# A change to a kernel

A Trainium2 kernel in Tile for eight cores. Each change is traced through the code before it is run; then its result is given, and at the end why.

## The inputs

From the reference program:

~~~python
kernel_name = 'mk_recurrent_d2_jaxref_r8_69b37c'
~~~

The reference program's inputs, by name, type and shape, before any split over the cores:

~~~text
L0_attn_x: bfloat16 [8, 512, 128]
L0_attn_Wq: bfloat16 [128, 128]
L0_attn_bq: bfloat16 [128]
L0_attn_Wk: bfloat16 [128, 128]
L0_attn_bk: bfloat16 [128]
L0_attn_Wv: bfloat16 [128, 128]
L0_attn_bv: bfloat16 [128]
L0_ffn_gate: bfloat16 [128, 8]
L0_ffn_W1: bfloat16 [8, 128, 256]
L0_ffn_b1: bfloat16 [8, 256]
L0_ffn_W2: bfloat16 [8, 256, 128]
L0_ffn_b2: bfloat16 [8, 128]
L1_attn_norm_w: bfloat16 [128]
L1_attn_in_proj_w: bfloat16 [512, 128]
L1_attn_conv_w: bfloat16 [256, 4]
L1_attn_conv_b: bfloat16 [256]
L1_attn_x_proj_w: bfloat16 [40, 256]
L1_attn_dt_proj_w: bfloat16 [256, 8]
L1_attn_dt_proj_b: bfloat16 [256]
L1_attn_A_log: bfloat16 [256, 16]
L1_attn_D: bfloat16 [256]
L1_attn_out_proj_w: bfloat16 [128, 256]
L1_ffn_centroids: bfloat16 [8, 128]
L1_ffn_gamma: bfloat16 [8, 128]
L1_ffn_beta: bfloat16 [8, 128]
L1_ffn_W1: bfloat16 [8, 512, 128]
L1_ffn_b1: bfloat16 [8, 512]
L1_ffn_W2: bfloat16 [8, 128, 512]
L1_ffn_b2: bfloat16 [8, 128]
~~~

## The kernel

This version passes the check below.

~~~python
import concourse.bass as bass
from concourse import mybir
from concourse.masks import make_identity
from contextlib import ExitStack
F32 = mybir.dt.float32
BF = mybir.dt.bfloat16
HF = mybir.dt.float16
AF = mybir.ActivationFunctionType
OP = mybir.AluOpType
AX = mybir.AxisListType
EPS = 1e-5
NEG = -1.0e30
T, D, TB = 512, 128, 4
E0, H0 = 8, 256
E1, F1 = 8, 512
DI, NS = 256, 16
def input_shard_spec():
    return {"L0_attn_x": (("core_a", "core_b", "hbm"), None, None)}
def kernel(tc, ins, outs):
    nc = tc.nc
    V, S, G, PE, SP = nc.vector, nc.scalar, nc.gpsimd, nc.tensor, nc.sync
    out = outs[0]
    with ExitStack() as ctx:
        cst = ctx.enter_context(tc.tile_pool(name="cst", bufs=1))
        wk = ctx.enter_context(tc.tile_pool(name="wk", bufs=1))
        rot = ctx.enter_context(tc.tile_pool(name="rot", bufs=4))
        pp = ctx.enter_context(tc.tile_pool(name="pp", bufs=1, space=bass.MemoryType.PSUM))
        flip, solo = [0], [False]
        def ps(name, tag=None, shape=(128, 512), dt=F32):
            if tag is None:
                flip[0] += 1
                tag = "pa" if solo[0] or flip[0] % 2 else "pb"
            bufs = {"pa": 3, "pb": 3, "acc": 2}[tag]
            return pp.tile(list(shape), dt, name=name, tag=tag, bufs=bufs)
        def sb(shape, dt, name, tag=None):
            return wk.tile(shape, dt, name=name, tag=tag or name)
        def con(shape, dt, name):
            return cst.tile(shape, dt, name=name)
        def mm(o, a, b, start=True, stop=True):
            PE.matmul(o, lhsT=a, rhs=b, start=start, stop=stop, skip_group_check=True)
        ctx.enter_context(tc.manual_schedule())
        S.preload_act_table_set("exp_and_others")
        wrm = con([128, T], BF, "wrm")
        V.memset(wrm[:], 0.0)
        def zpad(n, name, eng=V):
            t = con([128, n], BF, name)
            eng.memset(t[:], 0.0)
            return t
        vecs = zpad(128, "vecs")
        b20 = zpad(128, "b20")
        bvr = zpad(128, "bvr")
        idb = con([128, 128], BF, "idb")
        make_identity(nc, idb[:])
        cgb = zpad(128, "cgb")
        xpn = zpad(DI, "xpn")
        cbr = zpad(DI, "cbr")
        b11 = zpad(F1, "b11")
        b21 = zpad(128, "b21")
        nhalf = con([128, 4], F32, "nhalf")
        V.memset(nhalf[:], -0.5)
        xb = sb([128, TB, D], BF, "xb")
        gateb, wq, wkk, wv = con([128, E0], BF, "gateb"), con([128, 128], BF, "wq"), con([128, 128], BF, "wkk"), con([128, 128], BF, "wv")
        bqc = con([128, 1], BF, "bqc")
        w10 = con([128, E0, H0], BF, "w10")
        w20 = con([128, E0, 2, 128], BF, "w20")
        winp = con([128, 4, 128], BF, "winp")
        cwb = con([128, 2, 4], BF, "cwb")
        wout = con([128, DI], BF, "wout")
        dtp = con([128, 2, 8], BF, "dtp")
        alog = con([128, 2, NS], BF, "alog")
        w11t = con([128, 1, E1 * F1], BF, "w11t")
        w21t = con([128, 4, E1 * 128], BF, "w21t")
        SP.dma_start(out=xb[:].rearrange("p (h q) d -> p h (q d)", h=2), in_=ins["L0_attn_x"][0, :, :].rearrange("(h p q) d -> p h (q d)", h=2, q=2))
        S.dma_start(out=gateb[:], in_=ins["L0_ffn_gate"][:, :])
        SP.dma_start(out=wkk[:], in_=ins["L0_attn_Wk"][:, :])
        S.dma_start(out=wq[:], in_=ins["L0_attn_Wq"][:, :])
        S.dma_start(out=bqc[:], in_=ins["L0_attn_bq"][:].rearrange("(h o) -> h o", o=1))
        S.dma_start(out=wv[:], in_=ins["L0_attn_Wv"][:, :])
        G.dma_start(out=vecs[0:16, :], in_=ins["L0_ffn_b1"][:, :].rearrange("e (j h) -> (e j) h", h=128))
        G.dma_start(out=vecs[16:17, :], in_=ins["L1_attn_norm_w"][:].rearrange("(o h) -> o h", o=1))
        G.dma_start(out=vecs[17:19, :], in_=ins["L1_attn_dt_proj_b"][:].rearrange("(o h) -> o h", o=2))
        G.dma_start(out=vecs[19:21, :], in_=ins["L1_attn_D"][:].rearrange("(o h) -> o h", o=2))
        for q in range(2):
            SP.dma_start(out=w10[:, q * 4:q * 4 + 4, :], in_=ins["L0_ffn_W1"][q * 4:q * 4 + 4, :, :].rearrange("e d h -> d e h"))
        ones = con([128, T], BF, "ones")
        V.memset(ones[:], 1.0)
        SP.dma_start(out=bvr[0:1, :], in_=ins["L0_attn_bv"][:].rearrange("(o h) -> o h", o=1))
        SP.dma_start(out=cwb[:], in_=ins["L1_attn_conv_w"][:, :].rearrange("(i e) k -> e i k", e=128))
        SP.dma_start(out=cgb[0:8, :], in_=ins["L1_ffn_centroids"][:, :])
        SP.dma_start(out=cgb[8:16, :], in_=ins["L1_ffn_gamma"][:, :])
        SP.dma_start(out=cgb[16:24, :], in_=ins["L1_ffn_beta"][:, :])
        SP.dma_start(out=xpn[0:40, :], in_=ins["L1_attn_x_proj_w"][:, :])
        SP.dma_start(out=winp[:], in_=ins["L1_attn_in_proj_w"][:, :].rearrange("(i e) d -> e i d", e=128))
        SP.dma_start(out=dtp[:], in_=ins["L1_attn_dt_proj_w"][:, :].rearrange("(i e) k -> e i k", e=128))
        SP.dma_start(out=b20[0:8, :], in_=ins["L0_ffn_b2"][:, :])
        for q in range(2):
            SP.dma_start(out=w20[:, q * 4:q * 4 + 4, :, :], in_=ins["L0_ffn_W2"][q * 4:q * 4 + 4, :, :].rearrange("e (j h) d -> h e j d", h=128))
        SP.dma_start(out=wout[:], in_=ins["L1_attn_out_proj_w"][:, :])
        SP.dma_start(out=alog[:], in_=ins["L1_attn_A_log"][:, :].rearrange("(i e) k -> e i k", e=128))
        SP.dma_start(out=cbr[0:1, :], in_=ins["L1_attn_conv_b"][:].rearrange("(o h) -> o h", o=1))
        SP.dma_start(out=b11[0:8, :], in_=ins["L1_ffn_b1"][:, :])
        SP.dma_start(out=b21[0:8, :], in_=ins["L1_ffn_b2"][:, :])
        SP.dma_start_transpose(out=w11t[:], in_=ins["L1_ffn_W1"][:, :, :].rearrange("e f d -> (e f) d"))
        SP.dma_start_transpose(out=w21t[:], in_=ins["L1_ffn_W2"][:, :, :].rearrange("e d f -> (e d) f"))
        idh = con([128, 128], HF, "idh")
        G.tensor_copy(idh[:], idb[:])
        def warm(n, N=512):
            p = ps("pwarm", "pa" if solo[0] else "acc")
            for _ in range(n):
                mm(p[:, 0:N], wrm[:, 0:128], wrm[:, 0:N])
        warm(5)
        def stats(dst, src, nm, tbs):
            st = sb([128, len(tbs), 6], F32, nm + "st%d" % tbs[0])
            for k, t in enumerate(tbs):
                V.bn_stats(st[:, k, :], src[:, t, :])
            for k, t in enumerate(tbs):
                V.bn_aggr(dst[:, t, :], st[:, k, :])
        mv0 = sb([128, TB, 2], F32, "mv0")
        stats(mv0, xb, "l0", range(TB))
        r0 = sb([128, TB], F32, "r0")
        ve0 = sb([128, TB], F32, "ve0")
        V.tensor_scalar(ve0[:], mv0[:, :, 1], EPS, None, op0=OP.add)
        G.tensor_tensor(r0[:], ve0[:], nhalf[:], op=OP.pow)
        negi = con([128, 128], BF, "negi")
        G.tensor_scalar(negi[:], idb[:], NEG, 1.0, op0=OP.mult, op1=OP.mult)
        id2 = con([128, 128, 2], HF, "id2")
        G.tensor_copy(id2[:], idb[:].unsqueeze(2).to_broadcast([128, 128, 2]))
        pxr = ps("pxr")
        for t in range(TB):
            mm(pxr[:, t * 128:(t + 1) * 128], xb[:, t, :], idb[:])
        warm(3, 256)
        xtr = sb([128, T], BF, "xtr")
        S.copy(xtr[:], pxr[:])
        xn = sb([128, TB, D], HF, "xn")
        for t in range(TB):
            V.tensor_scalar(xn[:, t, :], xb[:, t, :], mv0[:, t, 0:1], r0[:, t:t + 1], op0=OP.subtract, op1=OP.mult)
        plg = ps("plg")
        for t in range(TB):
            mm(plg[:, t * 8:t * 8 + 8], xtr[:, t * 128:(t + 1) * 128], gateb[:])
        mm(plg[:, 32:40], ones[:, 0:128], gateb[:])
        pm = ps("pm")
        mm(pm[:, 0:128], wq[:], wkk[:])
        mm(pm[:, 128:129], wkk[:], bqc[:])
        mqk = con([128, 128], HF, "mqk")
        S.mul(mqk[:], pm[:, 0:128], 1.0 / 128)
        ccol = con([128, 1], F32, "ccol")
        S.mul(ccol[:], pm[:, 128:129], 1.0 / 128)
        warm(4, 256)
        pxt = ps("pxt")
        for t in range(TB):
            mm(pxt[:, t * 128:(t + 1) * 128], xn[:, t, :], idh[:])
        xnt = sb([128, T], HF, "xnt")
        S.copy(xnt[:, 0:256], pxt[:, 0:256])
        V.tensor_copy(xnt[:, 256:512], pxt[:, 256:512])
        pm2 = ps("pm2")
        mm(pm2[:, 256:384], wv[:], idb[:])
        mm(pm2[:, 384:512], vecs[:], idb[:])
        vcol = con([128, 24], F32, "vcol")
        V.tensor_copy(vcol[:], pm2[:, 384:408])
        wvt = con([128, 128], HF, "wvt")
        S.copy(wvt[:], pm2[:, 256:384])
        def b3(a):
            return a.unsqueeze(2).to_broadcast([128, TB, 8])
        def gating():
            lg = sb([128, TB, 8], F32, "lg")
            V.tensor_tensor(lg[:], plg[:, 32:40].unsqueeze(1).to_broadcast([128, TB, 8]), b3(mv0[:, :, 0]), op=OP.mult)
            V.tensor_tensor(lg[:], plg[:, 0:32].rearrange("p (t e) -> p t e", e=8), lg[:], op=OP.subtract)
            m1 = sb([128, TB], F32, "m1")
            V.tensor_reduce(m1[:], lg[:], axis=AX.X, op=OP.max)
            dl = sb([128, TB, 8], F32, "dl")
            V.tensor_tensor(dl[:], lg[:], b3(m1[:]), op=OP.subtract)
            V.tensor_tensor(dl[:], dl[:], b3(r0[:]), op=OP.mult)
            ex0 = sb([128, TB, 8], F32, "ex0")
            S.activation(ex0[:], dl[:], AF.Exp)
            eq = sb([128, TB, 8], F32, "eq")
            V.tensor_scalar(eq[:], dl[:], 0.0, NEG, op0=OP.is_ge, op1=OP.mult)
            V.tensor_tensor(eq[:], eq[:], dl[:], op=OP.add)
            m2 = sb([128, TB], F32, "m2")
            V.tensor_reduce(m2[:], eq[:], axis=AX.X, op=OP.max)
            mk = sb([128, TB, 8], F32, "mk")
            V.tensor_tensor(mk[:], dl[:], b3(m2[:]), op=OP.is_ge)
            yield
            V.tensor_tensor(mk[:], mk[:], ex0[:], op=OP.mult)
            ssum = sb([128, TB], F32, "ssum")
            V.tensor_reduce(ssum[:], mk[:], axis=AX.X, op=OP.add)
            zsum = sb([128, TB], F32, "zsum")
            V.tensor_reduce(zsum[:], ex0[:], axis=AX.X, op=OP.add)
            V.scalar_tensor_tensor(ssum[:], zsum[:], 1e-12, ssum[:], op0=OP.mult, op1=OP.max)
            V.reciprocal(ssum[:], ssum[:])
            V.tensor_tensor(wgt[:], mk[:], b3(ssum[:]), op=OP.mult)
            V.tensor_copy(wgp[:, :, 0:8], wgt[:])
            yield
        wgt = sb([128, TB, 8], F32, "wgt")
        wgp = sb([128, TB, 128], HF, "wgp")
        G.memset(wgp[:], 0.0)
        ohp = sb([128, TB, 128], HF, "ohp")
        amp = sb([128, TB, 128], HF, "amp")
        G.memset(ohp[:], 0.0)
        G.memset(amp[:], 0.0)
        cdg = con([128, 2, 4, 128], BF, "cdg")
        cw32 = con([128, 2, 4], F32, "cw32")
        G.tensor_copy(cw32[:], cwb[:])
        for i in range(2):
            for k in range(4):
                G.tensor_scalar(cdg[:, i, k, :], idb[:], cw32[:, i, k:k + 1], 1.0, op0=OP.mult, op1=OP.mult)
        ddg = con([128, 2, 128], HF, "ddg")
        for i in range(2):
            G.tensor_scalar(ddg[:, i, :], idb[:], vcol[:, 19 + i:20 + i], 0.5, op0=OP.mult, op1=OP.mult)
        cvw = con([128, 2, 4, 128], HF, "cvw")
        zw, wot = con([128, 2, 128], HF, "zw"), con([128, 2, 128], HF, "wot")
        xpt = con([128, 2, 128], HF, "xpt")
        dtpt = con([128, DI], BF, "dtpt")
        cgt = con([128, 24], F32, "cgt")
        centh = con([128, 8], BF, "centh")
        wdt = con([128, 2, DI], HF, "wdt")
        dtpp = con([128, 2, 128], BF, "dtpp")
        G.memset(dtpp[:], 0.0)
        G.tensor_copy(dtpp[:, :, 0:8], dtp[:])
        xpz = con([128, DI], BF, "xpz")
        G.memset(xpz[:], 0.0)
        G.tensor_copy(xpz[0:8, :], xpn[0:8, :])
        G.memset(xpt[:], 0.0)
        def prep1():
            for i in range(2):
                p = ps("pcw")
                mm(p[:], winp[:, i, :], cdg[:, i, :, :].rearrange("p k d -> p (k d)"))
                V.tensor_scalar(cvw[:, i, :, :].rearrange("p k d -> p (k d)"), p[:], vcol[:, 16:17], None, op0=OP.mult)
        def prep2():
            p = ps("pzw")
            for i in range(2):
                mm(p[:, i * 128:(i + 1) * 128], winp[:, 2 + i, :], idb[:])
                mm(p[:, 256 + i * 128:384 + i * 128], wout[:, i * 128:(i + 1) * 128], idb[:])
            S.mul(zw[:].rearrange("p i d -> p (i d)"), p[:, 0:256], vcol[:, 16:17])
            S.mul(wot[:].rearrange("p i d -> p (i d)"), p[:, 256:512], 0.5)
            p = ps("pxp")
            for i in range(2):
                mm(p[:, i * 128:(i + 1) * 128], xpn[:, i * 128:(i + 1) * 128], idb[:])
                mm(p[:, 256 + i * 128:384 + i * 128], dtpp[:, i, :], idb[:])
            S.copy(dtpt[:], p[:, 256:512])
            S.mul(xpt[:, :, 0:40], p[:, 0:256].rearrange("p (i d) -> p i d", d=128)[:, :, 0:40], 0.5)
        def prep3():
            p = ps("pwd")
            for i in range(2):
                mm(p[:, i * 256:(i + 1) * 256], xpz[:, i * 128:(i + 1) * 128], dtpt[:])
            S.mul(wdt[:].rearrange("p i d -> p (i d)"), p[:], 0.5)
        def prep0():
            p = ps("pcg")
            mm(p[:, 0:128], cgb[:], idb[:])
            V.tensor_copy(cgt[:], p[:, 0:24])
        nega = con([128, 2, NS], F32, "nega")
        a0 = sb([128, E0, 2, T], HF, "a0", "big")
        l1n = [0]
        DV = (6, 8, 9, 11, 12, 14)
        def l1(n, dve=()):
            for _ in range(n):
                k = l1n[0]
                l1n[0] += 1
                e, j = k // 2, k % 2
                p = ps("pu0")
                mm(p[:], w10[:, e, j * 128:(j + 1) * 128], xnt[:])
                bcol = vcol[:, k:k + 1]
                if k in dve:
                    V.tensor_scalar(a0[:, e, j, :], p[:], bcol, 0.0, op0=OP.add, op1=OP.max)
                else:
                    S.activation(a0[:, e, j, :], p[:], AF.Relu, bias=bcol)
        warm(3, 256)
        pg = ps("pg")
        mm(pg[:], mqk[:], xnt[:])
        gT = sb([128, T], HF, "gT")
        S.activation(gT[:], pg[:], AF.Identity, bias=ccol[:])
        gt = gating()
        next(gt)
        l1(2)
        nmx = sb([128, TB], BF, "nmx")
        for lb in range(TB):
            sl = slice(lb * 128, (lb + 1) * 128)
            p = ps("psc")
            mm(p[:], gT[:, sl], xnt[:], True, False)
            mm(p[:, sl], idb[:], negi[:], False, True)
            V.tensor_reduce(nmx[:, lb:lb + 1], p[:], axis=AX.X, op=OP.max, negate=True)
        pvv = ps("pvv")
        for t in range(TB):
            sl = slice(t * 128, (t + 1) * 128)
            mm(pvv[:, sl], xnt[:, sl], wvt[:], True, False)
            mm(pvv[:, sl], ones[:, 0:128], bvr[:], False, True)
        v1 = sb([128, TB, 129], HF, "v1")
        G.memset(v1[:, :, 128:129], 1.0)
        S.copy(v1[:, :, 0:128], pvv[:].rearrange("p (t d) -> p t d", d=128))
        prep0()
        G.tensor_copy(centh[:], cgt[:, 0:8])
        w11g = con([128, E1, F1], HF, "w11g")
        bet8 = con([128, E1, 128], BF, "bet8")
        G.memset(bet8[:], 0.0)
        for e in range(E1):
            G.tensor_copy(bet8[:, e, e:e + 1], cgt[:, 16 + e:17 + e])
        b1f = con([128, F1], HF, "b1f")
        for e in range(E1):
            G.tensor_scalar(w11g[:, e, :], w11t[:, 0, e * F1:(e + 1) * F1], cgt[:, 8 + e:9 + e], 1.0, op0=OP.mult, op1=OP.mult)
        l1(3)
        next(gt)
        pt = sb([128, TB, T], HF, "pt", "pt")
        for mb in range(TB):
            sl = slice(mb * 128, (mb + 1) * 128)
            p = ps("pst")
            mm(p[:], xnt[:, sl], gT[:], True, False)
            mm(p[:, sl], idb[:], negi[:], False, False)
            for lb in range(TB):
                mm(p[:, lb * 128:(lb + 1) * 128], nmx[:, lb:lb + 1].to_broadcast([128, 128]), idb[:], False, lb == TB - 1)
            S.activation(pt[:, mb, :], p[:], AF.Exp)
            l1(2, DV)
        l1(3, DV)
        pwt = ps("pwt")
        for t in range(TB):
            mm(pwt[:, t * 128:(t + 1) * 128], wgp[:, t, :], idh[:])
        wgT = sb([128, T], HF, "wgT")
        S.copy(wgT[:], pwt[:])
        rs = sb([128, TB], F32, "rs")
        att = sb([128, TB, D], F32, "att")
        def att_out(k):
            if True:
                pk = ps("patt")
                for q in range(2):
                    lb = 2 * k + q
                    for mb in range(TB):
                        mm(pk[:, q * 129:(q + 1) * 129], pt[:, mb, lb * 128:(lb + 1) * 128], v1[:, mb, :], mb == 0, mb == TB - 1)
                pv3 = pk[:, 0:258].rearrange("p (t d) -> p t d", d=129)
                V.reciprocal(rs[:, 2 * k:2 * k + 2], pv3[:, :, 128])
                for q in range(2):
                    lb = 2 * k + q
                    V.tensor_scalar(att[:, lb, :], pv3[:, q, 0:128], rs[:, lb:lb + 1], 0.5, op0=OP.mult, op1=OP.mult)
        pmoe = ps("pmoe", "acc")
        x1 = sb([128, TB, D], F32, "x1")
        mv1 = sb([128, TB, 2], F32, "mv1")
        va = sb([128, TB], F32, "va")
        rr = sb([128, TB], F32, "rr")
        hn = sb([128, TB, D], HF, "hn")
        hnt = sb([128, T + 4], HF, "hnt")
        G.memset(hnt[:, 0:4], 0.0)
        hnr = hnt[:, 4:T + 4].rearrange("p (h c q) -> p h q c", h=2, q=2)
        th0 = sb([128, T], F32, "th0")
        pend = []
        def acc_flush(keep=0):
            while len(pend) > keep:
                t, hf, yw = pend.pop(0)
                sl = slice(t * 128, (t + 1) * 128)
                for e4 in range(4):
                    mm(pmoe[:, sl], idh[:], yw[:, e4, :], False, hf == 1 and e4 == 3)
        def moe0_tb(t, hook=None):
            sl = slice(t * 128, (t + 1) * 128)
            mm(pmoe[:, sl], wgT[:, sl], b20[:], t == 0, False)
            for hf in range(2):
                p = ps("py0")
                for e4 in range(4):
                    e = hf * 4 + e4
                    for j in range(2):
                        mm(p[:, e4 * 128:(e4 + 1) * 128], a0[:, e, j, sl], w20[:, e, j, :], j == 0, j == 1)
                acc_flush(1)
                if hook is not None and hf == 1:
                    hook()
                yw = rot.tile([128, 4, 128], HF, name="yw")
                if hf == 0:
                    V.tensor_tensor(yw[:], p[:].rearrange("p (e d) -> p e d", d=128),
                                    wgt[:, t, hf * 4:hf * 4 + 4].unsqueeze(2).to_broadcast([128, 4, 128]), op=OP.mult)
                else:
                    for e4 in range(4):
                        S.mul(yw[:, e4, :], p[:, e4 * 128:(e4 + 1) * 128], wgt[:, t, 4 + e4:5 + e4])
                pend.append((t, hf, yw))
        ve1 = sb([128, TB], F32, "ve1")
        rho = sb([128, TB], F32, "rho")
        xn1 = sb([128, TB, D], HF, "xn1")
        def x1_half(k):
            cs = slice(k * 256, (k + 1) * 256)
            ts = slice(2 * k, 2 * k + 2)
            S.activation(th0[:, cs], pmoe[:, cs], AF.Tanh, scale=0.5)
            xv = x1[:, ts, :].rearrange("p t d -> p (t d)")
            V.scalar_tensor_tensor(xv, th0[:, cs], 1.0, pmoe[:, cs], op0=OP.add, op1=OP.mult)
            V.tensor_tensor(xv, xv, att[:, ts, :].rearrange("p t d -> p (t d)"), op=OP.mult)
            V.tensor_tensor(xv, xv, xb[:, ts, :].rearrange("p t d -> p (t d)"), op=OP.add)
            stats(mv1, x1, "l1", [2 * k, 2 * k + 1])
            V.tensor_scalar(va[:, ts], mv1[:, ts, 1], 1.0 + EPS, EPS * EPS, op0=OP.mult, op1=OP.add)
            G.tensor_tensor(rr[:, ts], va[:, ts], nhalf[:, ts], op=OP.pow)
        def rho_both():
            G.tensor_scalar(ve1[:], mv1[:, :, 1], EPS, 1.0, op0=OP.add, op1=OP.mult)
            G.tensor_tensor(rho[:], ve1[:], nhalf[:], op=OP.pow)
            G.tensor_tensor(rho[:], rho[:], va[:], op=OP.mult)
            G.tensor_tensor(rho[:], rho[:], rr[:], op=OP.mult)
        def xn1_all():
            for t in range(TB):
                V.tensor_scalar(xn1[:, t, :], hn[:, t, :], rho[:, t:t + 1], None, op0=OP.mult)
        def hn_half(k):
            for t in (2 * k, 2 * k + 1):
                V.tensor_scalar(hn[:, t, :], x1[:, t, :], mv1[:, t, 0:1], rr[:, t:t + 1], op0=OP.subtract, op1=OP.mult)
        pht = [None]
        def ht_half(k):
            pht[0] = ps("pht")
            for t in (2 * k, 2 * k + 1):
                mm(pht[0][:, t * 128:(t + 1) * 128], hn[:, t, :], idh[:])
            S.copy(hnr[:, k, :, :], pht[0][:, k * 256:(k + 1) * 256].rearrange("p (b c) -> p b c", b=2))
        K = 256
        x1f = x1[:].rearrange("p t d -> p (t d)")
        xi, pdt, pcb, pzz, zth, cls, R = {}, {}, {}, {}, {}, {}, {}
        zs = sb([128, 2, T], HF, "zs")
        dlt = sb([128, 2, T], F32, "dlt")
        du = sb([128, 2, T], HF, "du")
        dut = sb([128, TB, DI], HF, "dut")
        bt = sb([128, 8, TB, 2], HF, "bt")
        bd = sb([128, 8, TB, 128, 2], HF, "bd", "big")
        crep = sb([128, NS, T], HF, "crep")
        mrep = sb([128, E1, T], HF, "mrep")
        oht = sb([128, T], HF, "oht")
        mx = sb([128, TB], F32, "mx")
        al = sb([128, TB], F32, "al")
        am = sb([128, TB, 8], F32, "am")
        amT = sb([128, T], HF, "amT")
        c40 = con([128, 1], F32, "c40")
        G.memset(c40[:], 40.0)
        def hs(k):
            return slice(k * K, (k + 1) * K)
        ths = {}
        def conv(k):
            xi[k] = sb([128, 2, K], HF, "xi%d" % k)
            for i in range(2):
                p = ps("pxi", "pb")
                for c in range(4):
                    mm(p[:, 0:K], cvw[:, i, c, :], hnt[:, 1 + c + k * K:1 + c + k * K + K], c == 0, False)
                mm(p[:, 0:K], cbr[:, i * 128:(i + 1) * 128], ones[:, 0:K], False, True)
                th = rot.tile([128, K], F32, name="th")
                S.activation(th[:], p[:, 0:K], AF.Tanh, scale=0.5)
                ths[k, i] = th, p
        def xi_v(k, i):
            th, p = ths[k, i]
            V.scalar_tensor_tensor(xi[k][:, i, :], th[:], 1.0, p[:, 0:K], op0=OP.add, op1=OP.mult)
        def chain_z():
            for k in range(2):
                p = ps("pz")
                for i in range(2):
                    mm(p[:, i * K:(i + 1) * K], zw[:, i, :], hnt[:, 4 + k * K:4 + k * K + K])
                zsb = rot.tile([128, 2 * K], HF, name="zsb", bufs=2)
                zr = rot.tile([128, 2 * K], F32, name="zr", bufs=2)
                S.mul(zsb[:], p[:], 2.0)
                S.activation(zr[:], p[:], AF.Relu, bias=c40[:])
                yield
                S.activation(zr[:], zr[:], AF.Exp, scale=-1.0, bias=c40[:])
                yield
                S.activation(zr[:], zr[:], AF.Ln, bias=1.0)
                yield
                S.activation(zr[:], zr[:], AF.Exp, scale=-1.0)
                G.tensor_tensor(zs[:, :, hs(k)], zr[:].rearrange("p (i c) -> p i c", i=2), zsb[:].rearrange("p (i c) -> p i c", i=2), op=OP.mult)
                yield
        def front_b(k):
            p = ps("pdt", "acc")
            for i in range(2):
                for j in range(2):
                    mm(p[:, i * K:(i + 1) * K], wdt[:, j, i * 128:(i + 1) * 128], xi[k][:, j, :], j == 0, j == 1)
            pdt[k] = p
            p = ps("pcb")
            for i in range(2):
                mm(p[:, 0:K], xpt[:, i, :], xi[k][:, i, :], i == 0, i == 1)
            for b in range(2):
                for i in range(2):
                    mm(p[:, K + b * 16:K + b * 16 + 16], xi[k][:, i, b * 128:(b + 1) * 128], xpt[:, i, 8:24], i == 0, i == 1)
            pcb[k] = p
        def softplus_a(k, i):
            cl = rot.tile([128, K], F32, name="cl")
            V.tensor_scalar(cl[:], pdt[k][:, i * K:(i + 1) * K], vcol[:, 17 + i:18 + i], 40.0, op0=OP.add, op1=OP.min)
            cls[k, i] = cl
        def softplus_e(k, i):
            S.activation(cls[k, i][:], cls[k, i][:], AF.Exp)
        def softplus_l(k, i):
            S.activation(cls[k, i][:], cls[k, i][:], AF.Ln, bias=1.0)
        cdr = nc.dram_tensor("cdr", [2, NS, K], HF)
        mdr = nc.dram_tensor("mdr", [2, E1, K], HF)
        def c_out(k):
            csb = sb([128, K], HF, "csb%d" % k)
            (S.copy if k else V.tensor_copy)(csb[0:40, :], pcb[k][0:40, 0:K])
            SP.dma_start(out=cdr[k, :, :], in_=csb[24:40, :])
        def c_rep(k, q):
            SP.dma_start(out=crep[:, q * 8:(q + 1) * 8, hs(k)], in_=cdr[k, q * 8:(q + 1) * 8, :].partition_broadcast(128))
        def m_rep(k):
            SP.dma_start(out=mrep[:, :, hs(k)], in_=mdr[k, :, :].partition_broadcast(128))
        def b_out(k):
            V.tensor_copy(bt[:, :, 2 * k:2 * k + 2, :], pcb[k][:, K:K + 32].rearrange("p (b a c) -> p a b c", b=2, c=2))
        def mk_bd(sp, eng=V, ts=slice(0, TB), n=TB):
            eng.tensor_tensor(bd[:, sp, ts, :, :], id2[:].unsqueeze(1).to_broadcast([128, n, 128, 2]),
                              bt[:, sp, ts, :].unsqueeze(2).to_broadcast([128, n, 128, 2]), op=OP.mult)
        def bd_half(sp, k, eng=V):
            mk_bd(sp, eng, slice(2 * k, 2 * k + 2), 2)
        def delta(k, i):
            dl(k, i)
            du_(k, i)
        def dl(k, i):
            V.scalar_tensor_tensor(dlt[:, i, hs(k)], pdt[k][:, i * K:(i + 1) * K], vcol[:, 17 + i:18 + i], cls[k, i][:], op0=OP.add, op1=OP.max)
        def du_(k, i):
            V.scalar_tensor_tensor(du[:, i, hs(k)], dlt[:, i, hs(k)], 0.5, xi[k][:, i, :], op0=OP.mult, op1=OP.mult)
        def dut_t(k, i, sc=1.0):
            p = ps("pdu")
            for b in range(2):
                t = 2 * k + b
                mm(p[:, b * 128:(b + 1) * 128], du[:, i, t * 128:(t + 1) * 128], idh[:])
            S.mul(dut[:, 2 * k:2 * k + 2, i * 128:(i + 1) * 128], p[:, 0:K].rearrange("p (t d) -> p t d", d=128), sc)
        def route_a1(k):
            R["psc", k] = ps("psc1")
            for b in range(2):
                mm(R["psc", k][:, b * 8:b * 8 + 8], hnr[:, k, b, :], centh[:])
        def route_a2(k):
            ts = slice(2 * k, 2 * k + 2)
            sc = R["psc", k][:, 0:16].rearrange("p (t e) -> p t e", e=8)
            V.tensor_reduce(mx[:, ts], sc, axis=AX.X, op=OP.max)
            V.tensor_tensor(ohp[:, ts, 0:8], sc, mx[:, ts].unsqueeze(2).to_broadcast([128, 2, 8]), op=OP.is_ge)
        def route_b(k):
            p = ps("poh")
            for b in range(2):
                mm(p[:, b * 128:(b + 1) * 128], ohp[:, 2 * k + b, :], idh[:])
            V.tensor_copy(oht[:, hs(k)].rearrange("p (c b) -> p b c", b=2), p[:, 0:K].rearrange("p (b c) -> p b c", b=2))
            SP.dma_start(out=mdr[k, :, :], in_=oht[0:8, hs(k)])
        def chain_r():
            V.tensor_tensor(al[:], rho[:], mx[:], op=OP.mult)
            V.tensor_scalar(al[:], al[:], -1.0, 80.0, op0=OP.mult, op1=OP.min)
            yield
            S.activation(al[:], al[:], AF.Exp)
            yield
            yield
            V.tensor_scalar(al[:], al[:], 1.0, None, op0=OP.add)
            V.reciprocal(al[:], al[:])
            V.tensor_tensor(am[:], ohp[:, :, 0:8], b3(al[:]), op=OP.mult)
            V.tensor_copy(amp[:, :, 0:8], am[:])
            yield
            yield
            p = ps("pam")
            for t in range(TB):
                mm(p[:, t * 128:(t + 1) * 128], amp[:, t, :], idh[:])
            S.copy(amT[:], p[:])
        def chain_f():
            vb = sb([128, T], F32, "vb")
            sp1 = sb([128, T], F32, "sp1", "th0")
            for k in range(2):
                S.activation(vb[:, hs(k)], pdt[k][:, K:2 * K], AF.Identity, bias=vcol[:, 18:19])
            for _ in range(3):
                yield
            G.tensor_scalar(sp1[:], vb[:], 40.0, 1.0, op0=OP.min, op1=OP.mult)
            yield
            yield
            S.activation(sp1[:], sp1[:], AF.Exp)
            S.activation(sp1[:], sp1[:], AF.Ln, bias=1.0)
            yield
            V.tensor_tensor(dlt[:, 1, :], vb[:], sp1[:], op=OP.max)
            for k in range(2):
                G.tensor_tensor(du[:, 1, hs(k)], dlt[:, 1, hs(k)], xi[k][:, 1, :], op=OP.mult)
            yield
            yield
            dut_t(0, 1, 0.5)
            yield
            dut_t(1, 1, 0.5)
        def b1fold():
            p = ps("pb1", "pb")
            for e in range(E1):
                mm(p[:], bet8[:, e, :], w11t[:, 0, e * F1:(e + 1) * F1], e == 0, False)
                if e in (1, 5):
                    yield
            mm(p[:], idb[:], b11[:], False, True)
            R["pb1"] = p
        def chain_m():
            xm = sb([128, E1, T], HF, "xm")
            a1 = sb([128, 4, T], HF, "a1", "pt")
            def mask(k, e):
                V.tensor_tensor(xm[:, e:e + 2, hs(k)], hnt[:, 4 + k * K:4 + k * K + K].unsqueeze(1).to_broadcast([128, 2, K]),
                                mrep[:, e:e + 2, hs(k)], op=OP.mult)
            def layer1(k):
                for f2 in range(2):
                    p = ps("pu1")
                    for g in range(2):
                        f = f2 * 2 + g
                        o = p[:, g * K:(g + 1) * K]
                        for e in range(E1):
                            mm(o, w11g[:, e, f * 128:(f + 1) * 128], xm[:, e, hs(k)], e == 0, False)
                            if g * 8 + e in (5, 11):
                                yield
                        mm(o, b1f[:, f * 128:(f + 1) * 128], oht[:, hs(k)], False, True)
                    S.activation(a1[:, f2 * 2:f2 * 2 + 2, hs(k)], p[:].rearrange("p (f c) -> p f c", f=2), AF.Relu)
                    yield
            mask(0, 0)
            mask(0, 2)
            mask(0, 4)
            mask(0, 6)
            yield
            for _ in layer1(0):
                yield
            acc = ps("pffn", "acc")
            a1r = a1[:].rearrange("p f (h c q) -> p f h q c", h=2, q=2)
            pend = []
            def flush(keep):
                while len(pend) > keep:
                    t, hf, yw = pend.pop(0)
                    for e4 in range(4):
                        mm(acc[:, t * 128:(t + 1) * 128], idh[:], yw[:, e4, :], False, hf == 1 and e4 == 3)
            for t in range(TB):
                sl = slice(t * 128, (t + 1) * 128)
                if t == 2:
                    for _ in layer1(1):
                        yield
                for hf in range(2):
                    p = ps("py1")
                    for f in range(4):
                        mm(p[:], a1r[:, f, t // 2, t % 2, :], w21t[:, f, hf * 512:(hf + 1) * 512], f == 0, f == 3)
                        if f == 1:
                            flush(1)
                            yield
                    if hf == 0:
                        mm(acc[:, sl], amT[:, sl], b21[:], t == 0, False)
                        mm(acc[:, sl], idh[:], xn1[:, t, :], False, False)
                    yw = rot.tile([128, 4, 128], HF, name="yw")
                    for e4 in range(4):
                        S.mul(yw[:, e4, :], p[:, e4 * 128:(e4 + 1) * 128], am[:, t, hf * 4 + e4:hf * 4 + e4 + 1])
                    pend.append((t, hf, yw))
                    if t == 0:
                        mask(1, 4 * hf)
                        mask(1, 4 * hf + 2)
                    yield
            flush(1)
            yield
            flush(0)
            yield
            sg = sb([128, T], F32, "sg")
            S.activation(sg[:], acc[:], AF.Relu, bias=c40[:])
            S.activation(sg[:], sg[:], AF.Exp, scale=-1.0, bias=c40[:])
            yield
            S.activation(sg[:], sg[:], AF.Ln, bias=1.0)
            S.activation(sg[:], sg[:], AF.Exp, scale=-1.0)
            yield
            yield
            g1 = sb([128, T], F32, "g1", "att")
            V.tensor_tensor(g1[:], acc[:], sg[:], op=OP.mult)
            R["g1"] = g1
        pbs, das, hcs, py = {}, {}, {}, {}
        N = 2 * NS
        yz = sb([128, 2, T], HF, "yz")
        yzr = yz[:].rearrange("p i (h c q) -> p i h q c", h=2, q=2)
        def stage_a(u):
            i, s_ = divmod(u, NS)
            da = rot.tile([128, T], F32, name="da", bufs=5)
            S.activation(da[:], dlt[:, i, :], AF.Exp, scale=nega[:, i, s_:s_ + 1])
            das[u] = da
        def stage_b(u):
            i, s_ = divmod(u, NS)
            pb = ps("pb", "pb")
            for t in range(TB):
                mm(pb[:, t * 128:(t + 1) * 128], dut[:, t, i * 128:(i + 1) * 128], bd[:, s_ // 2, t, :, s_ % 2])
            pbs[u] = pb
        def stage_s(u):
            i, s_ = divmod(u, NS)
            h = rot.tile([128, T], HF, name="h", bufs=9)
            V.tensor_tensor_scan(h[:], das.pop(u)[:], pbs.pop(u)[:], 0.0, op0=OP.mult, op1=OP.add)
            hc = rot.tile([128, T], HF, name="hc", bufs=9)
            (V if u == N - 1 else G).tensor_tensor(hc[:], h[:], crep[:, s_, :], op=OP.mult)
            hcs[u] = hc
        def stage_y(u):
            i, s_ = divmod(u, NS)
            if s_ == 0:
                py[i] = ps("py", "pa" if i else "acc")
                for k in range(2):
                    mm(py[i][:, hs(k)], ddg[:, i, :], xi[k][:, i, :], k == 0, False)
            mm(py[i][:], idh[:], hcs.pop(u)[:], False, s_ == NS - 1)
        every, mine = {}, {}
        for k in range(2):
            every[k] = sb([128, 8, K], BF, "every%d" % k)
            mine[k] = sb([128, K], BF, "mine%d" % k)
        prep1()
        moe0_tb(0)
        att_out(0)
        att_out(1)
        moe0_tb(1)
        prep2()
        moe0_tb(2, lambda: x1_half(0))
        prep3()
        moe0_tb(3)
        S.activation(nega[:], alog[:], AF.Exp)
        hn_half(0)
        acc_flush()
        solo[0] = True
        x1_half(1)
        ht_half(0)
        bf = b1fold()
        next(bf)
        conv(0)
        V.tensor_scalar(nega[:], nega[:], -1.0, None, op0=OP.mult)
        xi_v(0, 0)
        hn_half(1)
        next(bf)
        xi_v(0, 1)
        ht_half(1)
        route_a1(0)
        conv(1)
        S.preload_act_table_set("natural_log_exp_and_others")
        route_a2(0)
        xi_v(1, 0)
        route_b(0)
        xi_v(1, 1)
        front_b(0)
        rho_both()
        softplus_a(0, 0)
        softplus_e(0, 0)
        softplus_l(0, 0)
        b_out(0)
        bd_half(0, 0, G)
        c_out(0)
        m_rep(0)
        front_b(1)
        softplus_a(1, 0)
        softplus_e(1, 0)
        softplus_l(1, 0)
        dl(0, 0)
        b_out(1)
        du_(0, 0)
        bd_half(0, 1, G)
        mk_bd(1, G)
        mk_bd(2, G)
        c_out(1)
        c_rep(0, 0)
        c_rep(1, 0)
        for _ in bf:
            pass
        warm(3, 256)
        dl(1, 0)
        dut_t(0, 0)
        stage_a(0)
        du_(1, 0)
        dut_t(1, 0)
        route_a1(1)
        stage_a(1)
        route_a2(1)
        LAG, AHEAD, yn = 6, 3, [0]
        stage_b(0)
        V.tensor_copy(b1f[:], R["pb1"][:])
        stage_b(1)
        stage_a(2)
        stage_b(2)
        chains = [chain_f(), chain_r(), chain_m(), chain_z()]
        m_from = 1
        with tc.collective(replica_groups=[list(range(8))], shared_outs=[every[0][:], every[1][:]], sems=2) as cc:
            for u in range(N):
                stage_s(u)
                if u == 0:
                    route_b(1)
                    c_rep(0, 1)
                    c_rep(1, 1)
                    m_rep(1)
                if u in (2, 4, 6, 8, 10):
                    mk_bd(u // 2 + 2)
                if u + AHEAD < N:
                    stage_a(u + AHEAD)
                if u >= 1:
                    next(chains[0], None)
                if u >= 1:
                    next(chains[1], None)
                if u >= 1:
                    next(chains[3], None)
                if u >= m_from:
                    next(chains[2], None)
                    if u in (3, 5, 7, 8, 9, 10, 11, 12, 13):
                        next(chains[2], None)
                if u < 2:
                    warm(4 + 4 * u, 256)
                if u == 6:
                    xn1_all()
                if yn[0] >= NS + 1 and "yz0" not in R:
                    R["yz0"] = True
                    V.tensor_tensor(yz[:, 0, :], py[0][:], zs[:, 0, :], op=OP.mult)
                if u + AHEAD < N:
                    stage_b(u + AHEAD)
                while len(hcs) > (LAG if u < 16 else max(2, LAG - (u - 14) // 3)):
                    stage_y(yn[0])
                    yn[0] += 1
            for _ in chains[2]:
                pass
            po = ps("po", "pb")
            for t in range(TB):
                sl = slice(t * 128, (t + 1) * 128)
                mm(po[:, sl], idh[:], xn1[:, t, :], t == 0, False)
                mm(po[:, sl], yzr[:, 0, t // 2, t % 2, :], wot[:, 0, :], False, False)
            for u in range(yn[0], N):
                stage_y(u)
            x1f = x1[:].rearrange("p t d -> p (t d)")
            x2 = sb([128, T], F32, "x2", "th0")
            for k in range(2):
                V.tensor_tensor(yz[:, 1, hs(k)], py[1][:, hs(k)], zs[:, 1, hs(k)], op=OP.mult)
            for k in range(2):
                for b in range(2):
                    t = 2 * k + b
                    mm(po[:, t * 128:(t + 1) * 128], yzr[:, 1, k, b, :], wot[:, 1, :], False, True)
                V.tensor_tensor(x2[:, hs(k)], po[:, hs(k)], R["g1"][:, hs(k)], op=OP.mult)
                V.tensor_tensor(mine[k][:], x2[:, hs(k)], x1f[:, hs(k)], op=OP.add)
                cc.remote_dma_broadcast_einops(every[k][:], mine[k][:], remote_sem=cc.sems[k], repeat="R p f -> S p R f")
                cc.wait_inc(cc.sems[k], 16, acquire=[every[k][:]])
            for k in range(2):
                SP.dma_start(out=out[:, k * K:(k + 1) * K, :].rearrange("r (p q) d -> p r (q d)", q=2), in_=every[k][:])
~~~

## The check

Each version is built for the chip and then run in the instruction-level simulator with its race detector on. The run must end, and the outputs must be finite and agree with the reference within bounds. A version can fail by a data race, a semaphore race, a deadlock, NaN or inf, wrong values, a read of memory that it has not written, or a refusal by the build. The simulator fills memory that was never written with NaN and refuses most reads of bytes that still belong to an earlier tile. Tile gives a tile its slot at its first write; tiles of one tag take their slots in the order in which the code first writes them, while other ready work may be reordered; a deadlock over slots is found when the kernel is built.

## Change 1, to the kernel above

~~~diff
--- before.py
+++ after.py
@@ -519,7 +519,6 @@
             yield
             S.activation(al[:], al[:], AF.Exp)
             yield
-            yield
             V.tensor_scalar(al[:], al[:], 1.0, None, op0=OP.add)
             V.reciprocal(al[:], al[:])
             V.tensor_tensor(am[:], ohp[:, :, 0:8], b3(al[:]), op=OP.mult)
@@ -537,7 +536,7 @@
                 S.activation(vb[:, hs(k)], pdt[k][:, K:2 * K], AF.Identity, bias=vcol[:, 18:19])
             for _ in range(3):
                 yield
-            G.tensor_scalar(sp1[:], vb[:], 40.0, 1.0, op0=OP.min, op1=OP.mult)
+            V.tensor_scalar(sp1[:], vb[:], 40.0, None, op0=OP.min)
             yield
             yield
             S.activation(sp1[:], sp1[:], AF.Exp)
@@ -756,14 +755,13 @@
                     next(chains[3], None)
                 if u >= m_from:
                     next(chains[2], None)
-                    if u in (3, 5, 7, 8, 9, 10, 11, 12, 13):
+                    if 3 <= u <= 11:
                         next(chains[2], None)
                 if u < 2:
                     warm(4 + 4 * u, 256)
                 if u == 6:
                     xn1_all()
-                if yn[0] >= NS + 1 and "yz0" not in R:
-                    R["yz0"] = True
+                if u == 25:
                     V.tensor_tensor(yz[:, 0, :], py[0][:], zs[:, 0, :], op=OP.mult)
                 if u + AHEAD < N:
                     stage_b(u + AHEAD)
~~~

### Trace

1. The diff, in order.
 - `chain_r` loses one `yield` between the Exp of `al` and the Vector work, so `am`, `amp`, `pam` and `amT` all move one trip earlier.
 - `chain_f`: the clamp of `vb` into `sp1` moves from `G` to `V`, with one op instead of two.
 - The loop's second `next(chains[2], None)` runs for u = 3..11 instead of u in (3, 5, 7..13).
 - The `yz[:, 0, :]` product is tied to u == 25 instead of `yn[0] >= NS + 1`, and the key `R["yz0"]` goes.

2. `chain_r` by trips, starting at u = 1. Trip 1 does `al` mult and min; trip 2 the Exp; trip 3 (was 4) writes `am` and `amp`; trip 4 is empty; trip 5 (was 6) issues `pam` and `S.copy(amT[:], p[:])`. The Exp on Scalar precedes its Vector reader in program order, so Tile sees a write and then a read and places the semaphore. That order holds.

3. Does the earlier `pam` overfill tag "pa" (3 slots)? `chain_z` opens `pz` at u = 1 and u = 5. At u = 5 a `pu1` may be open, with `pam` and then `pz` behind it: three tiles, three slots. Both `pam` and `pz` have their Scalar readers in the same trip, and `pu1` gets its Relu before the following `py1` is first written. No cycle arises there.

4. `V.tensor_scalar(sp1[:], vb[:], 40.0, None, op0=OP.min)`: fp32, SBUF to SBUF, one immediate, legal on Vector. `vb` is written by Scalar at u = 1 and the clamp comes at u = 4. The slot `sp1` takes from "th0" had its last read in `x1_half(1)`, before the loop. The Exp on `sp1` follows at u = 6. Closed.

5. The `yz` hunk: is `py[0]` complete at u = 25? The count is yn = u - 5 up to u = 16 (11), 13 at u = 17, 15 at u = 19, 17 at u = 20, 22 at u = 24. `stage_y(15)`, which stops the group, is issued at u = 20. The old condition fired at u = 21; the new trip is later. No further "acc" tile follows `py[0]` and `pffn`, and `yzr[:, 0, ...]` is read only after the loop. `zs` is finished by u = 8. Closed.

6. `chain_m` steps, old schedule. u = 1: the masks. u = 2: first `pu1` up to index 5. u = 3: to 11, then finish. u = 4: second `pu1` to 5. u = 5: to 11, then finish. u = 6, a single step: `py1` for t = 0, hf = 0, stopping after f == 1. u = 7: f = 2 and 3, then the `acc` matmuls.

7. New schedule. u = 1, 2, 3 are the same. u = 4 now takes two steps: second `pu1` to 5, then to 11. u = 5: the finish with Relu, then `acc = ps("pffn", "acc")` and `py1` with f = 0, 1, yield. u = 6, first step: f = 2, 3, then, as hf == 0, `mm(acc[:, sl], amT[:, sl], b21[:], t == 0, False)` and `mm(acc[:, sl], idh[:], xn1[:, t, :], False, False)`.

8. Who has written these operands by then? `amT` is copied at u = 5, before this read. `am` comes at u = 3. `xn1` is written only by `xn1_all()`, called under `if u == 6:`, which stands below the `next(chains[2], None)` lines in the loop body. So at u = 6 the matmul reading `xn1[:, 0, :]` is traced before any write of `xn1`.

9. Could something else cover the bytes? `xn1 = sb([128, TB, D], HF, "xn1")` has its own tag with one slot, no memset, and no other writer. Under `manual_schedule` the code's order is the order in which dependencies are recorded: the later `V.tensor_scalar` becomes a write after this read, not its producer. In the old schedule the same matmul came at u = 7, behind `xn1_all()`. The read therefore meets bytes never written.

10. The remaining place: `pffn` is now first written before `py[0]` (end of u = 6), swapping their "acc" slots. Both earlier tenants, `pdt[0]` and `pdt[1]`, have their last reads in `chain_f` at u = 1, so both slots come free.

11. Weighing: one fault, certain on every schedule, in the read of `xn1[:, 0, :]` at u = 6. It should be met as a read of unwritten memory before any NaN reaches an output or values are compared. The other hunks hold.

Verdict before the run: it reads memory that it has not written, or goes out of bounds (chance of passing: 3 in 100).

### Result

The version read memory that it had not written, or went out of bounds.

~~~text
concourse.bass_interp.WorkerFailure: Worker process crashed during simulation: 1 (exit code 1), 2 (exit code 1), 3 (exit code 1), 4 (exit code 1), 5 (exit code 1), 6 (exit code 1), 7 (exit code 1), 8 (exit code 1)
Worker 1 raised RuntimeError: Attempt to read data for sbuf tensor xn1_482 (id: 94) accessed memory that's uninitialized
(The other workers' errors are in this exception's `raised`, and on stderr.)
~~~

## Trying a fix

Steps 7 to 9 found this: the uninitialized sbuf tensor xn1_482 (id: 94) is the tile `xn1`, read at u = 6 above the call `xn1_all()`. A repair can write it earlier; calling it at u = 5 keeps the denser schedule of `chain_m`.

~~~diff
--- before.py
+++ after.py
@@ -760,5 +760,5 @@
                 if u < 2:
                     warm(4 + 4 * u, 256)
-                if u == 6:
+                if u == 5:
                     xn1_all()
                 if u == 25:
~~~

The call now comes at the end of trip 5, after `chain_m` has stopped behind f == 1 of its first `py1`, so all four slices of `xn1` are written before the matmul of u = 6. Its inputs `hn` and `rho` are written before the loop, and the tile has its own slot. `amT` is copied at u = 5. No tile or PSUM slot is added; the remaining risk is a fault in the denser interleaving of "pa" and "acc" tiles. Chance of passing: 94 in 100.

The patched version passed the check.

The run confirms that the version with `xn1_all()` at u = 5 passes with the rest of change 1 in place; it was not run on a chip. The patch cures the fault and gives up no part of the change; four Vector instructions only move one trip up. An earlier write is not the only possible repair: single steps of `chain_m` at u = 4 and u = 6 would put the read back at u = 7 (not run). In trip 5 `stage_b(8)` still follows the call. A call before the loop, after `rho_both()`, would also precede the read (not run). No hunk of change 1 was tested alone.

## Why change 1 failed

A read traced before the only write of its tile has no producer to wait for. The rule comes from the code and is borne out by both runs. Before the change, the first `chain_m` step that reads `xn1` fell at u = 7, one trip after `xn1_all()`.

A chip would be harmed too: the code puts the matmul ahead of the write, so it would add whatever bytes `xn1[:, 0, :]` held to `acc` (not run).

The trace in hindsight. Steps 7 to 9 decided it, and they hold: the recount of `chain_m` steps and the place of `xn1_all()` lower in the loop body. The patched version keeps the other edits (the `V` clamp, the shorter `chain_r`, the `yz` product at u == 25, the swapped "acc" slots), so the questions of steps 3, 4, 5 and 10 are settled for this check, for the edits together. No second fault showed.

To carry over. When a change alters how many steps of a generator run per loop trip, recount which trip each operand is first read in, and compare it, including the order of lines inside that trip, with where its first writer is called.
